# Four-layer graph network with attention and tensor-product messages over edges

A Trainium2 kernel in raw Bass, and a series of changes to it. Each change is traced through the code, then its result is given.

Each of four layers walks the edge chunks in `TURNS` turns of `RING` chunks, with five slots for indices, gathered rows and outputs. For every chunk the pool engine gathers `J - PE_COLS[l][r]` column blocks of node rows from `h_table` by indirect DMA, and the tensor engine produces the other blocks by one-hot matmuls into PSUM tiles, which the vector engine picks out, with `h0_mask` in layers 0, 2 and 3. Layer 0 builds the one-hot tiles on the vector engine, and the scalar engine casts them and stores them in `hots`, from which later layers load them. The vector engine then runs segmented scans over the edges, and after the loop the node rows are gathered, normalised and stored as the next layer's table; the last layer stores to `out` instead. Every order between engines and DMAs comes from counted semaphores, and in this version a `pace` memset guarded by `pause_ended` follows each row gather.

## The inputs

The reference program's inputs, by name, type and shape:

~~~text
x: float32 [12500, 32]
src: int32 [400000]
dst: int32 [400000]
edge_attr_3: float32 [400000, 3]
edge_attr_32: float32 [400000, 32]
edge_attr_5: float32 [400000, 5]
edge_weight1: float32 [400000, 1]
L1_gnn_Wq: float32 [32, 32]
L1_gnn_Wk: float32 [32, 32]
L1_gnn_Wv: float32 [32, 32]
L1_gnn_Wo: float32 [32, 32]
L2_gnn_W: float32 [32, 32]
L3_gnn_W: float32 [6, 8, 8]
~~~

## The kernel

This version passes the check below. Parts that the changes do not touch are left out, as marked.

~~~python
from contextlib import ExitStack
import math
import numpy as np
import concourse.bass as bass
from concourse import mybir
F32 = mybir.dt.float32
I32 = mybir.dt.int32
I16 = mybir.dt.int16
BF16 = mybir.dt.bfloat16
F32R = mybir.dt.float32r
ALU = mybir.AluOpType
ACT = mybir.ActivationFunctionType
AX_X = mybir.AxisListType.X
P = 128
D = 32
G = 4
J = 25
CH = D * J
RING = 5
LAYERS = 4
PT = 14
SH = 9
SINGLE, DIAG = 7, 3
COEFS = SINGLE + DIAG
PRODUCTS = 7
BIG = 1.0e30
FAR = -(2.0 ** 100)
H0 = 14
PE_COLS = ((8, 8, 8, 8, 8), (6, 6, 5, 5, 6), (8, 8, 8, 8, 8), (5, 5, 5, 4, 5))
PACE = 288
PE_MAX = max(max(c) for c in PE_COLS)
BIT_BUFS = (4, 4, 4, 4)
LOOK = (4, 4, 4, 4)
TILE_BUFS = (4, 2, 4, 2)
TILE_BANKS = ((4, 5, 7, 6), (4, 5), (2, 3, 4, 5), (4, 5))
LN_EPS = 1.0e-5
Z_EPS = 1.0e-6
START = 1
H0_BUF = (0, 1, 0, 1, 2)
SPANS = (slice(0, 512), slice(512, CH))
SINGLE_ROWS, SH_ROWS = 3 * G * SINGLE, 3 * G * COEFS
SPREAD_START = PRODUCTS * (RING - 1) + START
TILE_AFTER = (0, 2, 3, 4, 5)
M_COL, Z_COL = D, D + D // 2
LAYER3_TERMS = [(0, 0), (0, 1), (1, 2), (1, 3), (2, 2), (2, 5), (3, 2), (3, 5), (4, 5), (5, 4), (6, 4)]
def gnn_kernel(nc, x_in, src_c, src_pe, dst_c, dst_p, dst_blocks, pattern_c, sh_c, wq, wk, wv, wo, w2, w3,
               c_ones, c_tri, c_group, c_iota, c_half, c_diag, c_sel, c_expand, c_mz, c_coupling, c_target, c_shift, out):
    KT = x_in.shape[1]
    NCH = src_c.shape[0]
    TURNS = NCH // RING
    PIECES = KT // PT
    N_PAD = KT * P
    GE = NCH * CH
    E = G * GE
    PC = PT * D
    H1 = KT // H0
    KEYS = PE_MAX * (NCH + 2)
    assert NCH % RING == 0 and KT % PT == 0 and all(sum(PE_COLS[l]) % b[l] == 0 for l in range(LAYERS) for b in (TILE_BUFS, BIT_BUFS))
    assert all(sum(PE_COLS[l]) % LOOK[l] == 0 and all(n <= m for n, m in zip(PE_COLS[l], PE_COLS[0])) for l in range(LAYERS))
    assert LOOK[0] == TILE_BUFS[0] and all(LOOK[l] == BIT_BUFS[l] for l in range(1, LAYERS))
    h_table = nc.dram_tensor("h_table", [N_PAD, D], F32, kind="Internal").ap()
    q_table = nc.dram_tensor("q_table", [N_PAD, D], F32, kind="Internal").ap()
    q_edges = nc.dram_tensor("q_edges", [E + N_PAD, D], F32, kind="Internal").ap()
    key_rows = nc.dram_tensor("key_rows", [NCH + 2, PE_MAX * P], I16, kind="Internal").ap()
    h0_rows = nc.dram_tensor("h0_rows", [NCH + 2, PE_MAX * P], I16, kind="Internal").ap()
    hots = nc.dram_tensor("hots", [NCH + 3, PE_MAX, P, H1 * P], BF16, kind="Internal").ap()
    keep_flat = nc.dram_tensor("keep_flat", [E], F32, kind="Internal").ap()
    keep_rows = keep_flat.rearrange("(g c k) -> c g k", g=G, c=NCH)
    sh_split = nc.dram_tensor("sh_split", [NCH, 3, G * SINGLE * CH], BF16, kind="Internal").ap()
    diag_split = nc.dram_tensor("diag_split", [NCH, 3, G * DIAG * CH], BF16, kind="Internal").ap()
    sums = nc.dram_tensor("sums", [E, D], F32, kind="Internal").ap()
    attn = nc.dram_tensor("attn", [E, 2 * D], F32, kind="Internal").ap()
# ... lines 73 to 75 left out
    with ExitStack() as ctx:
        def sb(name, shape, dt=F32):
            return ctx.enter_context(nc.sbuf_tensor(name, shape, dt))
        def sem(name):
            return ctx.enter_context(nc.semaphore(name))
        def sems(name, n=RING):
            return [sem(f"{name}{r}") for r in range(n)]
# ... lines 83 to 90 left out
        idx = sb("idx", [P, RING, J], I32)
        first_idx = sb("first_idx", [G, 1], I32)
        first_q = sb("first_q", [G, D])
        rows = sb("rows", [P, RING, CH])
        edge_in = sb("edge_in", [P, RING, CH])
        keep_in = sb("keep_in", [P, RING, CH])
        keeps = [keep_in[:, r, :] for r in range(RING)]
        outs = sb("outs", [P, RING, 2 * CH])
        node_rows = outs[:, :, :].rearrange("p r c -> p (r c)")
        h_parts = sb("h_parts", [P, 2, KT * D], F32R)
        keys = sb("keys", [P, RING, PE_MAX * P], I16)
        h0_of = sb("h0_of", [P, KEYS], I16)
        h0_mask = sb("h0_mask", [P, PE_MAX, H0])
        tile_rows = sb("tile_rows", [P, H0 * D])
        target = sb("target", [P, H1, 2], I16)
        one_hots = [sb(f"one_hot{b}", [P, H1, P], F32R) for b in range(max(LOOK))]
        bit_hots = [sb(f"bit_hot{b}", [P, H1, P], BF16)[:, :, :] for b in range(2)]
        loaded_hots = [keys[:, b, 0:H1 * P].bitcast(BF16).rearrange("p (h n) -> p h n", n=P) for b in range(4)]
        work = sb("work", [P, 14, CH])
        (hT, qT, keep, qh, prod, u, d, Z, ph, O, mz_m, mz, nb, s_sb) = (work[:, k, :] for k in range(14))
        one_hot_lo = work[:, 5:7, :].rearrange("p a c -> p (a c)").bitcast(BF16).rearrange("p (j n) -> p j n", n=P)
        one_hot_hi = work[:, 7:9, :].rearrange("p a c -> p (a c)").bitcast(BF16)[:, 0:J * KT]\
            .rearrange("p (j n) -> p j n", n=KT)
        node_work = work[:, 10:14, :].rearrange("p a c -> p (a c)")[:, 0:6 * PC].rearrange("p (a c) -> p a c", c=PC)
        h_new, nT, nt = node_work[:, 0:2, :], node_work[:, 2:4, :], node_work[:, 4:6, :]
        mx = sb("mx", [P, CH + 1])
        sh_parts = u[:, :].bitcast(BF16)[:, 0:3 * J * COEFS].rearrange("p (k e) -> p k e", k=3)
        sh_rest = d[:, 0:J * COEFS]
        shT = [row[0:SH_ROWS, h * (CH // 2):(h + 1) * (CH // 2)].bitcast(BF16) for row in (u, d, Z) for h in range(2)][0:RING]
        weighted = [qT, qh, prod, ph]
        nb_wide = work[:, 12:14, :].rearrange("p a c -> p (a c)")[:, 0:CH + 1]
        mz_parts = qh[:, 0:3 * P].rearrange("p (a m) -> p a m", m=P)
        h0_width = max(PE_COLS[1]) * P // 2
        h0_keys = [work[0:H0, k, at:at + h0_width].bitcast(I16) for k, at in ((1, 0), (2, 0), (13, CH - h0_width))]
        h0_hots = [work[:, k, at:at + h0_width].bitcast(BF16) for k, at in ((8, 0), (9, 0), (11, CH - h0_width))]
        far = work[:, 9, h0_width:h0_width + H0 * D // 2].bitcast(BF16)
        pace = sb("pace", [P, PACE])
        bit_hots.append(mz[:, CH - H1 * P // 2:CH].bitcast(BF16).rearrange("p (h n) -> p h n", n=P))
        bit_hots.append(nb[:, 0:H1 * P // 2].bitcast(BF16).rearrange("p (h n) -> p h n", n=P))
        spare = work[:, 13, 6 * PC - 3 * CH:CH]
        samples = spare[:, 0:RING * J].bitcast(I32)
        dst_parts = spare[:, RING * J:RING * J + 2 * J].bitcast(I32).rearrange("p (a j) -> p a j", j=J)
        dst_pairs = spare[:, RING * J + 2 * J:RING * J + 4 * J].bitcast(I16).rearrange("p (a j b) -> p a j b", j=J, b=2)
        part_mean = prod[:, KT:5 * KT].rearrange("p (a k) -> p a k", k=KT)
        part_bias = hT[:, 0:4 * KT].rearrange("p (a k) -> p a k", k=KT)
        ones, tri, shift, corner = (mx[:, k * P:(k + 1) * P] for k in range(4))
        in_block = work[:, 5:9, :].rearrange("p a c -> p (a c)")[:, 0:KT * J].rearrange("p (k j) -> p k j", j=J)
        blocks = in_block.bitcast(I32)
        node_id, end = work[:, 9, 0:KT], work[:, 2, 0:KT]
        node_id_int = work[:, 9, KT:2 * KT].bitcast(I32)
        group_ones = sb("group_ones", [P, P])
        iota = sb("iota", [P, P], I16)
        half = sb("half", [P, 3])
        sel = sb("sel", [P, PRODUCTS, P], BF16)
        diag_of = sb("diag_of", [P, 2, J * DIAG])
        staged = [0]
        def stage(parts, *shape):
            n = int(np.prod(shape))
            at, staged[0] = staged[0], staged[0] + n
            flat = node_rows[0:parts, at:at + n]
            return flat if len(shape) == 1 else flat.rearrange("p (a b) -> p a b", b=shape[1])
        sel_f = stage(P, PRODUCTS * P)
# ... lines 153 to 173 left out
        psum = ctx.enter_context(nc.psum_tensor("psum", [P, 8 * 512], F32))
# ... lines 175 to 189 left out
        h0_stored, h0_loaded, h0_hot_made = sem("h0_stored"), sems("h0_loaded", 3), sem("h0_hot_made")
        hots_zeroed, hot_stored, hot_loaded = sem("hots_zeroed"), sems("hot_stored", BIT_BUFS[0]), sems("hot_loaded", 4)
        one_hot_made, one_hot_cast, tile_ready, tile_used, picked = sem("one_hot_made"), sem("one_hot_cast"), sem("tile_ready"), sem("tile_used"), sem("picked")
        rows_used, edge_used, keep_used = sems("rows_used"), sems("edge_used"), sems("keep_used")
# ... lines 194 to 199 left out
        sh_made, sh_stored, shT_loaded = sem("sh_made"), sem("sh_stored"), sems("shT_loaded")
        bcast_ready, weighted_ready, weighted_used = sem("bcast_ready"), sem("weighted_ready"), sem("weighted_used")
        msg_scanned = sem("msg_scanned")
        mask_made = sem("mask_made")
        step = sem("step")
        h_ready, h_stored = sem("h_ready"), sems("h_stored", 2)
        q_ready, q_stored, q_scattered = sem("q_ready"), sem("q_stored"), sem("q_scattered")
        first_loaded, first_gathered, first_stored = sem("first_loaded"), sem("first_gathered"), sem("first_stored")
        node_index_ready, node_gathered = sem("node_index_ready"), sems("node_gathered", PIECES)
        border_loaded = sem("border_loaded")
        prep_lhs, prep_ps = sem("prep_lhs"), sem("prep_ps")
        var_ready, std_ready = sem("var_ready"), sem("std_ready")
        part_in, part_exp = sem("part_in"), sem("part_exp")
        mix_in, mix_ps, mix_out = sem("mix_in"), sem("mix_ps"), sem("mix_out")
        x_ready, x_stored = sem("x_ready"), sem("x_stored")
        pause_begun, pause_ended = sem("pause_begun"), sem("pause_ended")
        block = ctx.enter_context(nc.Block())
        def use(l, t, more=0):
            return t + (l * TURNS + 1 + more)
        def gathers(l, t, r, more=0):
            each = 16 * (J - PE_COLS[l][r])
            return t * each + (each * (1 + more) + (16 * TURNS * (J - PE_COLS[l - 2][r]) if l >= 2 else 0))
        per_turn = [sum(c) for c in PE_COLS]
        def pauses(l, t, r, j):
            before = sum(TURNS * (RING * J - per_turn[k]) for k in range(l))
            return t * (RING * J - per_turn[l]) + (before + sum(J - PE_COLS[l][k] for k in range(r)) + j + START)
        tile_base = [sum(TURNS * per_turn[k] + PE_COLS[k][0] for k in range(l)) for l in range(LAYERS + 1)]
        def first_tile(l, chunk):
            return chunk // RING * per_turn[l] + sum(PE_COLS[l][0:chunk % RING])
        def tiles(l, chunk, which):
            return [first_tile(l, chunk) + q for q in which if q < PE_COLS[l][chunk % RING]]
        def place(l, i):
            chunk = max(c for c in range(3 * RING) if first_tile(l, c) <= i)
            return chunk, i - first_tile(l, chunk)
        one_hot_base = [tile_base[l] + sum(LOOK[0:l]) for l in range(LAYERS + 1)]
        def hots_of(l, t, i):
            chunk, q = place(l, i)
            c = bass.ds(chunk if t is None else t * RING + chunk, 1)
            return hots[c, PE_MAX - PE_COLS[l][chunk % RING] + q, :, :].rearrange("o p n -> (o p) n")
        def stores_of(t, i):
            n = i // BIT_BUFS[0] + 1
            return (n if t is None else t * (per_turn[0] // BIT_BUFS[0]) + n) * 16
        def loads_before(l, b):
            return sum(TURNS * per_turn[k] // BIT_BUFS[k] + (PE_COLS[k][0] + 3 * BIT_BUFS[k] - 2 - b) // BIT_BUFS[k]
                       for k in range(1, l) if b < BIT_BUFS[k])
        def loads_of(l, t, i):
            n = loads_before(l, i % BIT_BUFS[l]) + i // BIT_BUFS[l] + 1
            return (n if t is None else t * (per_turn[l] // BIT_BUFS[l]) + n) * 16
        def tile_no(base, l, t, i):
            return base[l] + i if t is None else t * per_turn[l] + (base[l] + i)
        def keys_use(l, t, chunk):
            n = l * (TURNS + (1 if chunk % RING < 2 else 0)) + chunk // RING + 1
            return n if t is None else t + n
        def h0_use(t, chunk):
            r = chunk % RING
            b = H0_BUF[r]
            n = chunk // RING * H0_BUF.count(b) + H0_BUF[0:r + 1].count(b)
            return b, n if t is None else t * H0_BUF.count(b) + n
        def h0_made(t, chunk):
            return chunk + 1 + START if t is None else t * RING + (chunk + 1 + START)
        def h0_before(t, chunk):
            r = chunk % RING
            back = min(k for k in range(1, RING + 1) if H0_BUF[r - k] == H0_BUF[r])
            return chunk - back + 1 + START if t is None else t * RING + (chunk - back + 1 + START)
        def chunk_no(l, t, r, more=0):
            return t * RING + (l * NCH + r + 1 + more)
        @block.sync
        def _(sp):
# ... lines 268 to 285 left out
            def store_h(n):
                q = n % PIECES
                sp.wait_ge(h_ready, n + 1)
                sp.dma_start(h_table[q * PT * P:(q + 1) * PT * P, :].rearrange("(k p) f -> p k f", p=P),
                             h_new[:, n % 2, :].rearrange("p (k f) -> p k f", f=D)).then_inc(h_stored[n % 2], 16)
# ... lines 291 to 293 left out
            sp.dma_start(key_rows.rearrange("c k -> (c k)").rearrange("(p n) -> p n", p=P), key_i16).then_inc(keys_stored, 16)
            sp.dma_start(h0_rows.rearrange("c k -> (c k)").rearrange("(p n) -> p n", p=P), h0_i16).then_inc(h0_stored, 16)
            def load_keys(l, t, chunk):
                n = PE_COLS[l][chunk % RING] * P
                c = bass.ds(chunk if t is None else t * RING + chunk, 1)
                sp.dma_start(keys[:, chunk % RING, 0:n], key_rows[c, PE_MAX * P - n:PE_MAX * P].broadcast_to([P, n]))\
                    .then_inc(keys_loaded[chunk % RING], 16)
            for l in range(LAYERS):
# ... lines 302 to 311 left out
                with sp.Fori(0, TURNS) as t:
                    for r in range(RING):
# ... lines 314 to 317 left out
                        for g in range(G):
                            sp.dma_start(keeps[r][D * g:D * g + D, :],
                                         keep_rows[c, g, :].broadcast_to([D, CH])).then_inc(keep_loaded[r], 16)
                        if l == 0:
                            sp.wait_ge(edge_used[r], t + START)
# ... lines 323 to 335 left out
                        if l == 0:
                            sp.wait_ge(one_hot_made, tile_no(one_hot_base, l, t, first_tile(l, max(r - 2, 0)) + START))
                            load_keys(l, t, r + 2)
                for r in range(RING):
                    sp.wait_ge(outs_stored[r], 16 * (l + 1) * TURNS + START)
                if l == 1:
                    last = attn_chunks[NCH - 1:NCH, D - 1:3 * D:D, (J - 1) * 2 * D:J * 2 * D]
                    sp.dma_start(border[:, :, :], last.broadcast_to([P, 3, 2 * D])).then_inc(border_loaded, 16)
                else:
                    last = sums_chunks[NCH - 1:NCH, D - 1:3 * D:D, (J - 1) * D:J * D]
                    sp.dma_start(border[:, :, 0:D], last.broadcast_to([P, 3, D])).then_inc(border_loaded, 16)
                for q in range(PIECES):
                    if l < LAYERS - 1:
                        store_h((l + 1) * PIECES + q)
                    if l == 0:
                        sp.wait_ge(q_ready, q + 1)
                        sp.dma_start(q_table[q * PT * P:(q + 1) * PT * P, :].rearrange("(k p) f -> p k f", p=P),
                                     node_rows[:, q * PC:(q + 1) * PC].rearrange("p (k f) -> p k f", f=D)).then_inc(q_stored, 16)
                    if l == LAYERS - 1:
                        sp.wait_ge(x_ready, q + 1)
                        sp.dma_start(out[:, q * PT:(q + 1) * PT, :], xs[:, q * PT:(q + 1) * PT, :]).then_inc(x_stored, 16)
            sp.wait_ge(x_stored, 16 * PIECES)
        @block.gpsimd
        def _(pool):
            pool.sem_inc(pause_ended, START)
            for l in range(LAYERS):
                if l == 0:
                    pool.wait_ge(keep_made, 1)
                if l == 1:
                    pool.wait_ge(q_zeroed, 16 * TURNS)
                    for q in range(PIECES):
                        pool.wait_ge(q_ready, q + 1)
                        for k in range(q * PT, (q + 1) * PT):
                            nc.gpsimd.indirect_dma_start(
                                out=q_edges[:, :], out_offset=bass.IndirectOffsetOnAxis(ap=begin_row[:, k:k + 1], axis=0),
                                in_=node_rows[:, k * D:(k + 1) * D], in_offset=None).then_inc(q_scattered, 16)
                    pool.wait_ge(first_loaded, 16)
                    pool.wait_ge(q_stored, 16 * PIECES)
                    nc.gpsimd.indirect_dma_start(
                        out=first_q[:, :], out_offset=None, in_=q_table[:, :],
                        in_offset=bass.IndirectOffsetOnAxis(ap=first_idx[:, :], axis=0)).then_inc(first_gathered, 16)
                    pool.wait_ge(first_gathered, 16)
                    pool.wait_ge(q_scattered, 16 * KT)
                    pool.dma_start(q_chunks[0, 0:P:D, 0:D], first_q[:, :]).then_inc(first_stored, 16)
                for a in range(2):
                    pool.wait_ge(h_stored[a], 16 * ((PIECES * (l + 1) + 1 - a) // 2))
                pool.wait_ge(parts_ready, PIECES * (l + 1))
                with pool.Fori(0, TURNS) as t:
                    for r in range(RING):
                        pool.wait_ge(rows_used[r], use(l, t, START - 1))
                        pool.wait_ge(idx_loaded[r], use(l, t) * 16)
                        pool.sem_inc(chunk_begun, 1)
                        for j in range(J - PE_COLS[l][r]):
                            nc.gpsimd.indirect_dma_start(
                                out=rows[:, r, j * D:(j + 1) * D], out_offset=None, in_=h_table[:, :],
                                in_offset=bass.IndirectOffsetOnAxis(ap=idx[:, r, j:j + 1], axis=0)).then_inc(rows_gathered[l % 2][r], 16)
                            pool.wait_ge(pause_ended, pauses(l, t, r, j))
                            pool.sem_inc(pause_begun, 1)
                            nc.gpsimd.memset(pace[:, :], 0.0).then_inc(pause_ended, 1)
                if l == 0:
                    pool.wait_ge(block_ready, 1)
                    for k in range(KT):
                        nc.gpsimd.indirect_dma_start(
                            out=blocks[:, k, :], out_offset=None, in_=dst_blocks[:, :],
                            in_offset=bass.IndirectOffsetOnAxis(ap=end_row[:, k:k + 1], axis=0)).then_inc(block_gathered, 16)
                    pool.wait_ge(node_index_ready, 1)
                for r in range(RING):
                    pool.wait_ge(outs_stored[r], 16 * (l + 1) * TURNS + START)
                table, width = (attn, 2 * D) if l == 1 else (sums, D)
                for k in range(KT):
                    nc.gpsimd.indirect_dma_start(
                        out=node_rows[:, k * width:(k + 1) * width], out_offset=None, in_=table[:, :],
                        in_offset=bass.IndirectOffsetOnAxis(ap=end_row[:, k:k + 1], axis=0)).then_inc(node_gathered[k // PT], 16)
        @block.scalar
        def _(act):
            for s in (*outs_stored, msg_scanned, sh_stored):
                act.sem_inc(s, START)
            def std(n):
                act.wait_ge(var_ready, n + 1)
                nc.scalar.activation(ln[:, 2, :], ln[:, 1, :], ACT.Sqrt, bias=eps[:, :], scale=1.0 / D).then_inc(std_ready, 1)
            def mix_copy(n, scale):
                act.wait_ge(mix_ps, n + 1)
                nc.scalar.activation(nT[:, 1, :], node_ps[:, 0:PC], ACT.Copy, scale=scale).then_inc(mix_out, 1)
            def store(l, t, r, chunks, width):
                act.wait_ge(outs_ready[r], use(l, t))
                act.dma_start(chunks[bass.ds(t * RING + r, 1)].rearrange("o p c -> (o p) c"),
                              outs[:, r, 0:width]).then_inc(outs_stored[r], 16)
            def cast_one_hot(l, t, i):
                if l == 0:
                    act.wait_ge(one_hot_made, tile_no(one_hot_base, l, t, i + 1 + START))
                    nc.scalar.activation(one_hots[i % LOOK[l]][:, :, :], bit_hots[i % BIT_BUFS[l]], ACT.Copy).then_inc(one_hot_cast, 1)
                    act.dma_start(hots_of(l, t, i), bit_hots[i % BIT_BUFS[l]].rearrange("p h n -> p (h n)"))\
                        .then_inc(hot_stored[i % BIT_BUFS[l]], 16)
                else:
                    act.wait_ge(hot_loaded[i % BIT_BUFS[l]], loads_of(l, t, i))
                    if t is not None or i >= LOOK[l]:
                        act.wait_ge(tile_ready, tile_no(tile_base, l, t, i + 1 - LOOK[l]))
                    nc.scalar.activation(one_hots[i % LOOK[l]][:, :, :], loaded_hots[i % BIT_BUFS[l]], ACT.Copy).then_inc(one_hot_cast, 1)
                    if t is not None or i > 0:
                        act.wait_ge(one_hot_cast, tile_no(one_hot_base, l, t, i))
                        load_hot(l, t, i + BIT_BUFS[l] - 1)
            def load_hot(l, t, i):
                b = i % BIT_BUFS[l]
                act.dma_start(loaded_hots[b].rearrange("p h n -> p (h n)"), hots_of(l, t, i)).then_inc(hot_loaded[b], 16)
            def load_first(l):
                if l == 1:
                    for b in range(BIT_BUFS[0]):
                        act.wait_ge(hot_stored[b], 16 * ((one_hot_base[1] + BIT_BUFS[0] - 1 - b) // BIT_BUFS[0]))
                    act.wait_ge(one_hot_made, one_hot_base[1] + START)
                else:
# ... lines 446 to 450 left out
            def cast_first(l):
                if l > 0:
                    act.wait_ge(parts_ready, PIECES * (l + 1))
                for i in range(PE_COLS[l][0] + LOOK[l]):
                    cast_one_hot(l, None, i)
            def cast_next(l, t, r, which):
                for i in tiles(l, r + 1, which):
                    cast_one_hot(l, t, i + LOOK[l])
# ... lines 459 to 461 left out
            for c in range(NCH + 1, NCH + 3):
                act.dma_start(hots[c].rearrange("k p n -> p k n"),
                              qT.bitcast(BF16)[:, 0:H1 * P].unsqueeze(1).broadcast_to([P, PE_MAX, H1 * P])).then_inc(hots_zeroed, 16)
            act.wait_ge(keep_made, 1)
            act.dma_start(keep_flat.rearrange("(p n) -> p n", p=P), keep_all).then_inc(keep_stored, 16)
            cast_first(0)
            act.wait_ge(hots_zeroed, 32)
            with act.Fori(0, TURNS) as t:
                act.dma_start(q_edges[bass.ds(t * (RING * P * J), RING * P * J), :].rearrange("(p r a) f -> p r (a f)", p=P, r=RING),
                              qT.unsqueeze(1).broadcast_to([P, RING, CH])).then_inc(q_zeroed, 16)
                for r in range(RING):
                    cast_next(0, t, r, range(PE_MAX))
                    store(0, t, r, sums_chunks, CH)
            load_first(1)
            for q in range(PIECES):
                std(PIECES + q)
                mix_copy(q, float(D) ** -0.5)
            def load_h0(t, chunk):
                b, _ = h0_use(t, chunk)
                c = bass.ds(chunk if t is None else t * RING + chunk, 1)
                n = PE_COLS[1][chunk % RING] * P
                act.dma_start(h0_keys[b][:, 0:n], h0_rows[c, PE_MAX * P - n:PE_MAX * P].broadcast_to([H0, n])).then_inc(h0_loaded[b], 16)
            act.wait_ge(parts_ready, PIECES * 2)
            act.wait_ge(h0_stored, 16)
            act.wait_ge(q_zeroed, 16 * TURNS)
            for chunk in range(2):
                load_h0(None, chunk)
            cast_first(1)
            with act.Fori(0, TURNS) as t:
                for r in range(RING):
                    n = chunk_no(0, t, r)
                    act.wait_ge(h0_hot_made, h0_before(t, r + 2))
                    load_h0(t, r + 2)
                    act.wait_ge(keep_loaded[r], use(1, t) * (16 * G))
                    nc.scalar.activation(nb, keeps[r], ACT.Copy, scale=BIG, bias=-BIG).then_inc(nb_ready, 1)
                    cast_next(1, t, r, range(2))
                    act.wait_ge(rise_ready, n)
# ... lines 499 to 503 left out
                    nc.scalar.activation(u, u, ACT.Exp, scale=-1.0).then_inc(decay_ready, 1)
                    cast_next(1, t, r, range(2, PE_MAX))
                    store(1, t, r, attn_chunks, 2 * CH)
            load_first(2)
# ... lines 508 to 532 left out
        def _(pe):
# ... lines 534 to 539 left out
            def tile_at(base, l, c, i, each):
                return base[l] + i if c is None else c * each + (base[l] + i)
            def gather_tile(l, c, i, each=None):
                b, hot = i % TILE_BUFS[l], i % LOOK[l]
                pe.wait_ge(one_hot_cast, tile_at(one_hot_base, l, c, i + 1, each or PE_COLS[l][0]))
                if c is not None or i >= TILE_BUFS[l]:
                    pe.wait_ge(tile_used, tile_at(tile_base, l, c, i + 1 - TILE_BUFS[l], each or PE_COLS[l][0]))
                if l == 1:
                    chunk, q = place(l, i)
# ... lines 549 to 558 left out
            def gather_first(l):
                pe.wait_ge(parts_ready, PIECES * (l + 1))
                for i in range(PE_COLS[l][0]):
                    gather_tile(l, None, i)
# ... lines 563 to 580 left out
            def mix(n, weight):
                pe.wait_ge(mix_in, n + 1)
                nc.tensor.matmul(node_ps[:, 0:PC], weight[:, :], nT[:, 0, :], start=True, stop=True).then_inc(mix_ps, 1)
# ... lines 584 to 612 left out
            def spread(t, r, n):
                pe.wait_ge(weighted_ready, t * (RING * PRODUCTS) + (r * PRODUCTS + max(n - 1, 0) + START))
                if n == 0:
                    pe.wait_ge(shT_loaded[r], t * 32 + 32)
                for cols in SPANS:
                    last = nc.tensor.matmul(bcast[n % 2][:, cols], sel[0:SH_ROWS, n, :], shT[r][:, cols], start=True, stop=True)
                last.then_inc(bcast_ready, 1)
# ... lines 620 to 641 left out
        def _(v):
# ... lines 643 to 645 left out
            def link(ins):
                steps[0] += 1
                ins.then_inc(step, 1)
                v.wait_ge(step, steps[0])
            def by_edge(ap):
                return ap.rearrange("p (i j) -> p j i", j=J)
            def pairs(ap):
                return ap.rearrange("p a (n b) -> p a n b", b=2)
            def spread_over(ap, n):
                return ap.unsqueeze(2).broadcast_to([P, ap.shape[1], n])
# ... lines 656 to 662 left out
            def parts_of(q):
                return [h_parts[:, k, q * PC:(q + 1) * PC].rearrange("p (f k) -> p k f", f=D) for k in range(2)]
            def layer_norm(n, q):
# ... lines 666 to 678 left out
                nc.vector.scalar_tensor_tensor(out=h.rearrange("p (k f) -> p k f", f=D), in0=xc, scalar=0.0,
                                               in1=spread_over(ln[:, 3, :], D), op0=ALU.max, op1=ALU.mult).then_inc(h_ready, 1)
                v.wait_ge(h_ready, n + 1)
                high, low = parts_of(q)
# ... lines 683 to 707 left out
            def make_one_hot(l, t, i):
# ... lines 709 to 711 left out
                if t is not None or i >= BIT_BUFS[l]:
                    v.wait_ge(one_hot_cast, tile_no(one_hot_base, l, t, i + 1 - BIT_BUFS[l]))
                    v.wait_ge(hot_stored[i % BIT_BUFS[l]], stores_of(t, i - BIT_BUFS[l]))
                nc.vector.tensor_tensor(pairs(bit_hots[i % BIT_BUFS[l]]),
                                        pairs(keys[:, chunk % RING, q * P:(q + 1) * P].unsqueeze(1)).broadcast_to(by_pair),
                                        target[:, :, :].unsqueeze(2).broadcast_to(by_pair), ALU.is_equal).then_inc(one_hot_made, 1)
            def mask_h0(l, t, chunk):
                n = PE_COLS[l][chunk % RING]
                at = chunk * PE_MAX + PE_MAX - n
                of = h0_of[:, bass.ds(at if t is None else t * (RING * PE_MAX) + at, n)]
                nc.vector.tensor_tensor(h0_mask[:, 0:n, :], of.unsqueeze(2).broadcast_to([P, n, H0]),
                                        iota[:, 0:H0].unsqueeze(1).broadcast_to([P, n, H0]), ALU.is_equal).then_inc(mask_made, 1)
            def make_h0_hot(t, chunk):
                b, n = h0_use(t, chunk)
                v.wait_ge(h0_loaded[b], n * 16)
                w = PE_COLS[1][chunk % RING] * P
                nc.vector.tensor_scalar(h0_hots[b][0:H0, 0:w], h0_keys[b][:, 0:w], half[0:H0, 2:3], None, ALU.is_equal).then_inc(h0_hot_made, 1)
            def pick(l, t, i):
                (chunk, q), b = place(l, i), i % TILE_BUFS[l]
# ... lines 731 to 739 left out
                if q == 0:
                    mask_h0(l, t, chunk)
                    v.wait_ge(mask_made, (t * RING if t is not None else 0) + (max(l - 1, 0) * (NCH + 1) + chunk + 1))
                v.wait_ge(tile_ready, tile_no(tile_base, l, t, i + 1))
                if t is not None or tile_base[l] + i > 0:
                    v.wait_ge(picked, tile_no(tile_base, l, t, i))
                nc.vector.tensor_tensor(tile_rows[:, :].rearrange("p (f h) -> p f h", f=D),
                                        banks[TILE_BANKS[l][b]][:, 0:H0 * D].rearrange("p (f h) -> p f h", f=D),
                                        h0_mask[:, q:q + 1, :].broadcast_to([P, D, H0]), ALU.mult).then_inc(tile_used, 1)
                if l == 0:
                    make_one_hot(l, t, i + TILE_BUFS[l])
# ... lines 751 to 754 left out
            def pick_first(l):
                if l == 0:
                    for i in range(TILE_BUFS[l]):
                        make_one_hot(l, None, i)
                for i in range(PE_COLS[l][0]):
                    pick(l, None, i)
            def pick_next(l, t, r, which):
                for i in tiles(l, r + 1, which):
                    pick(l, t, i)
            def wait_rows(l, t, r):
                v.wait_ge(rows_gathered[l % 2][r], gathers(l, t, r))
                v.wait_ge(picked, tile_no(tile_base, l, t, first_tile(l, r + 1)))
# ... lines 767 to 796 left out
            def last_of(ap):
                return ap[:, CH - 1:CH]
# ... lines 799 to 824 left out
            with v.Fori(0, TURNS) as t:
                for r in range(RING):
                    at = [0]
                    def then(ins, r=r, at=at, t=t):
                        at[0] += 1
                        ins.then_inc(step, 1)
                        v.wait_ge(step, t * (RING * per_chunk) + (steps0 + r * per_chunk + at[0]))
                    pick_next(0, t, r, range(2))
                    wait_rows(0, t, r)
# ... lines 834 to 849 left out
            A = [work[:, k, 0:KT] for k in (3, 4, 5, 6, 7, 8, 9)]
# ... lines 851 to 895 left out
            v.wait_ge(node_index_ready, 1)
            def piece(q, width=D, at=0):
                return node_rows[:, q * PT * width:(q + 1) * PT * width].rearrange("p (k f) -> p k f", f=width)[:, :, at:at + D]
            agg = nt[:, 0, :].rearrange("p (k f) -> p k f", f=D)
            part = nt[:, 1, :].rearrange("p (k f) -> p k f", f=D)
            def parts_sum(rows_of_piece, weights):
                link(nc.vector.tensor_tensor(agg, rows_of_piece, spread_over(weights[:, 0, :], D), ALU.mult))
                for g in range(3):
                    link(nc.vector.tensor_tensor(part, spread_over(weights[:, g + 1, :], D),
                                                 border[:, g:g + 1, 0:D].broadcast_to([P, PT, D]), ALU.mult))
                    link(nc.vector.tensor_tensor(agg, agg, part, ALU.add))
            def mixed(n, rows_in, rows_out):
                nc.vector.transpose(nT[:, 0, :], rows_in).then_inc(mix_in, 1)
                v.wait_ge(mix_out, n + 1)
                return nc.vector.transpose(rows_out, nT[:, 1, :])
            def add_h(summand, q):
                high, low = parts_of(q)
                whole = nT[:, 0, :].rearrange("p (k f) -> p k f", f=D)
                link(nc.vector.tensor_tensor(whole, high, low, ALU.add))
                link(nc.vector.tensor_tensor(agg, summand, whole, ALU.add))
            def node_start(l, q):
                if q == 0:
                    v.wait_ge(border_loaded, 16 * (l + 1))
                    v.wait_ge(one_hot_cast, one_hot_base[l + 1])
                v.wait_ge(node_gathered[q], 16 * PT * (l + 1))
                return xs[:, q * PT:(q + 1) * PT, :], slice(q * PT, (q + 1) * PT)
# ... lines 922 to 949 left out
            def attend(t, r):
                at, n = [0], chunk_no(0, t, r)
                row = outs[:, r, :].rearrange("p (j f) -> p j f", j=J)
                def then(ins):
                    at[0] += 1
                    ins.then_inc(step, 1)
                    v.wait_ge(step, t * (RING * per_chunk1) + (steps1 + r * per_chunk1 + at[0]))
                v.wait_ge(keep_loaded[r], use(1, t) * (16 * G))
                then(nc.vector.tensor_tensor_scan(qh_ps, keeps[r], in_ps, last_of(qh_ps), ALU.mult, ALU.add))
                nc.vector.tensor_tensor(prod, qh_ps, hT, ALU.mult).then_inc(prod_ready, 1)
                pick_next(1, t, r, range(2))
                v.wait_ge(nb_ready, n)
# ... lines 962 to 980 left out
            def turn_mz(t, r):
                make_h0_hot(t, r + 2)
                v.wait_ge(mz_made, chunk_no(0, t, r))
                row = outs[:, r, :].rearrange("p (j f) -> p j f", j=J)
                nc.vector.transpose(row[:, :, D:2 * D], by_edge(acc_wide)).then_inc(outs_ready[r], 1)
                v.wait_ge(outs_ready[r], use(1, t))
# ... lines 987 to 999 left out
            for q in range(PIECES):
# ... lines 1001 to 1006 left out
                for g in range(3):
                    link(nc.vector.scalar_tensor_tensor(out=w[:, g + 1, :], in0=part_mask[:, g + 1, ks], scalar=border[:, g, M_COL:M_COL + 1],
                                                        in1=part_bias[:, g + 1, ks], op0=ALU.mult, op1=ALU.add))
                    link(nc.vector.tensor_tensor(top, top, w[:, g + 1, :], ALU.max))
                nc.vector.tensor_tensor(w, w, top.unsqueeze(1).broadcast_to([P, 4, PT]), ALU.subtract).then_inc(part_in, 1)
                v.wait_ge(part_exp, q + 1)
                link(nc.vector.tensor_tensor(w, w, part_mask[:, :, ks], ALU.mult))
# ... lines 1014 to 1025 left out
            def plain_chunk(l, t, r, messages, then):
                v.wait_ge(keep_loaded[r], use(l, t) * (16 * G))
                then(nc.vector.tensor_tensor_scan(acc_wide, keeps[r], messages, last_of(acc_wide), ALU.mult, ALU.add))
                v.sem_inc(keep_used[r], 1)
                v.wait_ge(outs_stored[r], t * 16 + (l * TURNS * 16 + START))
                nc.vector.transpose(outs[:, r, 0:CH], by_edge(acc_wide)).then_inc(outs_ready[r], 1)
                v.wait_ge(outs_ready[r], use(l, t))
# ... lines 1033 to 1036 left out
            with v.Fori(0, TURNS) as t:
                for r in range(RING):
                    at = [0]
                    def then(ins, r=r, at=at, t=t):
                        at[0] += 1
                        ins.then_inc(step, 1)
                        v.wait_ge(step, t * (RING * per_chunk2) + (steps2 + r * per_chunk2 + at[0]))
                    v.wait_ge(edge_loaded[r], use(2, t) * 16)
                    v.wait_ge(sh_stored, t * (32 * RING) + (32 * r + START))
# ... lines 1046 to 1071 left out
            def next_rows(t, r):
                r1, more = (r + 1) % RING, (r + 1) // RING
                v.wait_ge(rows_gathered[1][r1], gathers(3, t, r1, more))
                v.wait_ge(picked, tile_no(tile_base, 3, t, first_tile(3, r + 2)))
                nc.vector.transpose(by_edge(hT), rows[:, r1, :]).then_inc(rows_used[r1], 1)
                v.wait_ge(rows_used[r1], use(3, t, START + more))
            def weigh(t, r, n):
                at = r * PRODUCTS + n
                v.wait_ge(bcast_ready, t * (RING * PRODUCTS) + (at + 1 + SPREAD_START))
                v.wait_ge(weighted_used, t * (RING * PRODUCTS) + (at + START))
                nc.vector.tensor_tensor(weighted[n % 4], bcast[n % 2], hT, ALU.mult).then_inc(weighted_ready, 1)
            def tensor_product(t, r):
                ahead = tiles(3, r + 1, range(PE_MAX))
                for n in range(2, PRODUCTS):
                    if n % 2 == 0:
                        pick(3, t, ahead[n // 2 - 1])
                    weigh(t, r, n)
                for i in ahead[3:]:
                    pick(3, t, i)
                v.wait_ge(weighted_ready, t * (RING * PRODUCTS) + ((r + 1) * PRODUCTS + START))
            def scan_messages(t, r):
                v.wait_ge(weighted_used, t * (RING * PRODUCTS) + ((r + 1) * PRODUCTS + 2 + START))
                v.wait_ge(keep_loaded[r], use(3, t) * (16 * G))
                nc.vector.tensor_tensor_scan(O, keeps[r], acc_wide, last_of(O), ALU.mult, ALU.add).then_inc(msg_scanned, 1)
                v.wait_ge(msg_scanned, t * RING + (r + 1 + START))
                v.sem_inc(keep_used[r], 1)
            def turn_messages(t, r):
                v.wait_ge(outs_stored[r], t * 16 + (3 * TURNS * 16 + START))
                nc.vector.transpose(outs[:, r, 0:CH], by_edge(O)).then_inc(outs_ready[r], 1)
                v.wait_ge(outs_ready[r], use(3, t))
# ... lines 1102 to 1129 left out
def coupling_coefficients():
# ... lines 1131 to 1141 left out
    def complex_cg(l1, l2, l3):
        C = np.zeros((2 * l1 + 1, 2 * l2 + 1, 2 * l3 + 1), np.complex128)
        for m1 in range(-l1, l1 + 1):
            for m2 in range(-l2, l2 + 1):
                if -l3 <= m1 + m2 <= l3:
                    C[m1 + l1, m2 + l2, m1 + m2 + l3] = coefficient(l1, m1, l2, m2, l3, m1 + m2)
        return C
# ... lines 1149 to 1159 left out
    for l1, l2, l3 in ((0, 0, 0), (0, 1, 1), (1, 0, 1), (1, 1, 0), (1, 1, 1), (2, 1, 1)):
        C = np.einsum("ij,kl,mn,ikn->jlm", to_real(l1), to_real(l2), np.conj(to_real(l3)).T, complex_cg(l1, l2, l3)).real
        found.append(((l1, l2, l3), (C / np.linalg.norm(C)).astype(np.float32)))
    return found
def constants(KT):
# ... lines 1165 to 1202 left out
    C = cg[5][1].astype(np.float64)
# ... lines 1204 to 1226 left out
_INS = ("x_in", "src_c", "src_pe", "dst_c", "dst_p", "dst_blocks", "pattern_c", "sh_c", "wq", "wk", "wv", "wo", "w2", "w3",
        "c_ones", "c_tri", "c_group", "c_iota", "c_half", "c_diag", "c_sel", "c_expand", "c_mz", "c_coupling", "c_target", "c_shift")
def laid_out(a):
    n, e = a["x"].shape[0], a["src"].shape[0]
    KT = -(-n // (P * PT)) * PT
    NCH = e // (G * CH)
    assert NCH * G * CH == e and NCH % RING == 0
    def by_chunk(edges):
        return edges.reshape(G, NCH, D, J, -1).transpose(1, 0, 2, 3, 4).reshape(NCH, P, -1)
# ... lines 1236 to 1254 left out
def kernel(**inputs):
# ... lines 1256 to 1260 left out
    args = [nc.dram_tensor(name, a.shape, mybir.dt.from_np(a.dtype), kind="ExternalInput").ap() for name, a in arrays.items()]
    args.append(nc.dram_tensor("out", arrays["x_in"].shape, F32, kind="ExternalOutput").ap())
# ... lines 1263 to 1267 left out
~~~

## The check

Each version is built for the chip and then run in the instruction-level simulator with its race detector on. The run must end, and the outputs must be finite and agree with the reference within bounds. A version can fail by a data race (a PSUM bank conflict among them), a semaphore race, a deadlock, NaN or inf, wrong values, a read of memory that it has not written, or a refusal by the build. The simulator fills memory that was never written with NaN and refuses most reads of bytes that still belong to an earlier tile.

## Change 1, to the kernel above

~~~diff
--- before.py
+++ after.py
@@ -103,7 +103,7 @@
         h0_mask = sb("h0_mask", [P, PE_MAX, H0])
         tile_rows = sb("tile_rows", [P, H0 * D])
         target = sb("target", [P, H1, 2], I16)
-        one_hots = [sb(f"one_hot{b}", [P, H1, P], F32R) for b in range(max(LOOK))]
+        one_hots = [sb(f"one_hot{b}", [P, H1, P], F32R) for b in range(max(TILE_BUFS))]
         bit_hots = [sb(f"bit_hot{b}", [P, H1, P], BF16)[:, :, :] for b in range(2)]
         loaded_hots = [keys[:, b, 0:H1 * P].bitcast(BF16).rearrange("p (h n) -> p h n", n=P) for b in range(4)]
         work = sb("work", [P, 14, CH])
@@ -220,9 +220,6 @@
             each = 16 * (J - PE_COLS[l][r])
             return t * each + (each * (1 + more) + (16 * TURNS * (J - PE_COLS[l - 2][r]) if l >= 2 else 0))
         per_turn = [sum(c) for c in PE_COLS]
-        def pauses(l, t, r, j):
-            before = sum(TURNS * (RING * J - per_turn[k]) for k in range(l))
-            return t * (RING * J - per_turn[l]) + (before + sum(J - PE_COLS[l][k] for k in range(r)) + j + START)
         tile_base = [sum(TURNS * per_turn[k] + PE_COLS[k][0] for k in range(l)) for l in range(LAYERS + 1)]
         def first_tile(l, chunk):
             return chunk // RING * per_turn[l] + sum(PE_COLS[l][0:chunk % RING])
@@ -357,7 +354,6 @@
             sp.wait_ge(x_stored, 16 * PIECES)
         @block.gpsimd
         def _(pool):
-            pool.sem_inc(pause_ended, START)
             for l in range(LAYERS):
                 if l == 0:
                     pool.wait_ge(keep_made, 1)
@@ -389,9 +385,6 @@
                             nc.gpsimd.indirect_dma_start(
                                 out=rows[:, r, j * D:(j + 1) * D], out_offset=None, in_=h_table[:, :],
                                 in_offset=bass.IndirectOffsetOnAxis(ap=idx[:, r, j:j + 1], axis=0)).then_inc(rows_gathered[l % 2][r], 16)
-                            pool.wait_ge(pause_ended, pauses(l, t, r, j))
-                            pool.sem_inc(pause_begun, 1)
-                            nc.gpsimd.memset(pace[:, :], 0.0).then_inc(pause_ended, 1)
                 if l == 0:
                     pool.wait_ge(block_ready, 1)
                     for k in range(KT):
~~~

The change sizes `one_hots` by `max(TILE_BUFS)` and removes the `pauses` function with the pool engine's pause waits, semaphore increments and `pace` memset after each row gather. Two things are to be checked: whether no remaining wait on any engine depends on `pause_begun` or `pause_ended`, and whether back-to-back gathers into `rows` stay ordered by `rows_used`, `idx_loaded` and `rows_gathered` alone.

Apart from their declaration, `pause_begun` is touched by one printed line, `pool.sem_inc(pause_begun, 1)`, and `pause_ended` by three: `pool.sem_inc(pause_ended, START)`, `pool.wait_ge(pause_ended, pauses(l, t, r, j))` and the memset's `then_inc(pause_ended, 1)`. All four stand on the pool queue and all four go, together with `pauses`, so no printed wait is left short of increments. `max(TILE_BUFS)` and `max(LOOK)` are both 4, so `one_hots[i % LOOK[l]]` keeps its four buffers.

Gather `j` writes its own 32 columns, `rows[:, r, j * D:(j + 1) * D]`, so the gathers of one chunk may land in any order. Layer 0 has 25 - 8 = 17 per chunk, each adding 16, and `wait_rows` waits for `gathers(0, t, r)`, which is 272 * (t + 1). Layer 2 shares that semaphore and adds the 272 * `TURNS` already counted.

The next turn cannot add early. The pool first waits for `rows_used[r]`, signalled by the transpose that reads the slot, and for `idx_loaded[r]`. The removed memset wrote only `pace`, which no printed line reads.

Verdict: it passes the check.

Result: the version passed the check.

## Change 2, to the kernel above

This one passes the check and is taken as given; later changes start from it.

~~~diff
--- before.py
+++ after.py
@@ -26,13 +26,13 @@
 BIG = 1.0e30
 FAR = -(2.0 ** 100)
 H0 = 14
-PE_COLS = ((8, 8, 8, 8, 8), (6, 6, 5, 5, 6), (8, 8, 8, 8, 8), (5, 5, 5, 4, 5))
+PE_COLS = ((8, 8, 8, 7, 8), (7, 7, 6, 6, 6), (8, 8, 8, 7, 8), (6, 6, 5, 5, 6))
 PACE = 288
 PE_MAX = max(max(c) for c in PE_COLS)
-BIT_BUFS = (4, 4, 4, 4)
-LOOK = (4, 4, 4, 4)
-TILE_BUFS = (4, 2, 4, 2)
-TILE_BANKS = ((4, 5, 7, 6), (4, 5), (2, 3, 4, 5), (4, 5))
+BIT_BUFS = (3, 4, 3, 4)
+LOOK = (3, 4, 3, 4)
+TILE_BUFS = (3, 2, 3, 2)
+TILE_BANKS = ((4, 5, 7), (4, 5), (3, 4, 5), (4, 5))
 LN_EPS = 1.0e-5
 Z_EPS = 1.0e-6
 START = 1
@@ -125,7 +125,6 @@
         h0_hots = [work[:, k, at:at + h0_width].bitcast(BF16) for k, at in ((8, 0), (9, 0), (11, CH - h0_width))]
         far = work[:, 9, h0_width:h0_width + H0 * D // 2].bitcast(BF16)
         pace = sb("pace", [P, PACE])
-        bit_hots.append(mz[:, CH - H1 * P // 2:CH].bitcast(BF16).rearrange("p (h n) -> p h n", n=P))
         bit_hots.append(nb[:, 0:H1 * P // 2].bitcast(BF16).rearrange("p (h n) -> p h n", n=P))
         spare = work[:, 13, 6 * PC - 3 * CH:CH]
         samples = spare[:, 0:RING * J].bitcast(I32)
@@ -389,9 +388,6 @@
                             nc.gpsimd.indirect_dma_start(
                                 out=rows[:, r, j * D:(j + 1) * D], out_offset=None, in_=h_table[:, :],
                                 in_offset=bass.IndirectOffsetOnAxis(ap=idx[:, r, j:j + 1], axis=0)).then_inc(rows_gathered[l % 2][r], 16)
-                            pool.wait_ge(pause_ended, pauses(l, t, r, j))
-                            pool.sem_inc(pause_begun, 1)
-                            nc.gpsimd.memset(pace[:, :], 0.0).then_inc(pause_ended, 1)
                 if l == 0:
                     pool.wait_ge(block_ready, 1)
                     for k in range(KT):
~~~

## Change 3, on top of change 2

~~~diff
--- before.py
+++ after.py
@@ -211,7 +211,7 @@
         part_in, part_exp = sem("part_in"), sem("part_exp")
         mix_in, mix_ps, mix_out = sem("mix_in"), sem("mix_ps"), sem("mix_out")
         x_ready, x_stored = sem("x_ready"), sem("x_stored")
-        pause_begun, pause_ended = sem("pause_begun"), sem("pause_ended")
+        pause_ended = sem("pause_ended")
         block = ctx.enter_context(nc.Block())
         def use(l, t, more=0):
             return t + (l * TURNS + 1 + more)
@@ -388,6 +388,7 @@
                             nc.gpsimd.indirect_dma_start(
                                 out=rows[:, r, j * D:(j + 1) * D], out_offset=None, in_=h_table[:, :],
                                 in_offset=bass.IndirectOffsetOnAxis(ap=idx[:, r, j:j + 1], axis=0)).then_inc(rows_gathered[l % 2][r], 16)
+                            nc.gpsimd.memset(pace[:, :], 0.0)
                 if l == 0:
                     pool.wait_ge(block_ready, 1)
                     for k in range(KT):
~~~

The change deletes the `pause_begun` semaphore and puts a `pace` memset, with no wait or semaphore increment, after each row gather on the pool engine. Two things are to be checked: whether successive memsets of `pace` count as ordered for the race detector without a semaphore between them, and whether nothing still built refers to `pause_begun` or waits on further `pause_ended` increments.

Every `nc.gpsimd.memset(pace[:, :], 0.0)` writes the same 128 by 288 floats. The first chunk of layer 0 runs 25 - 8 = 17 gathers, each followed by one memset. Between the memsets of j = 0 and j = 1 the pool queue holds only the second gather, which waits for nothing and increments `rows_gathered`. The waits on `rows_used[r]` and `idx_loaded[r]` stand before the loop over `j`, the memset has no `then_inc`, and nothing in the loop waits for it. The Trainium skill (GPSIMD Engine Reference) says that consecutive Pool instructions are no barrier: completion gates only what waits on the instruction's semaphore. The second write of `pace` is therefore unordered against the first.

The version it starts from has no printed line left that uses `pause_begun` beyond its declaration. `pause_ended` keeps `pool.sem_inc(pause_ended, START)` and has no printed waiter, and `pauses` has no printed caller, so this place holds.

On a chip each Q7 core would write zeros to its own 16 partitions in queue order, and no printed line reads `pace`. Only the check's rule is broken, already at j = 1 of the first chunk.

Verdict: it fails with a data race.

Result: the version failed with a data race.

~~~text
RaceCondition: Single-core race (core 0)
WRITE(pace) without proper synchronization with prior op WRITE(pace) which is Pool instruction #6, but this WRITE is only synchronized with Pool instructions through #4.
Prior Instruction I-1039 :  PL Memset out=[dt.float32@pace_set:[[288, 128], [1, 288]]] mode=Const constant=0 
Current Instruction I-1043 :  PL Memset out=[dt.float32@pace_set:[[288, 128], [1, 288]]] mode=Const constant=0 
~~~

## Change 4, on top of change 2

~~~diff
--- before.py
+++ after.py
@@ -211,7 +211,6 @@
         part_in, part_exp = sem("part_in"), sem("part_exp")
         mix_in, mix_ps, mix_out = sem("mix_in"), sem("mix_ps"), sem("mix_out")
         x_ready, x_stored = sem("x_ready"), sem("x_stored")
-        pause_begun, pause_ended = sem("pause_begun"), sem("pause_ended")
         block = ctx.enter_context(nc.Block())
         def use(l, t, more=0):
             return t + (l * TURNS + 1 + more)
@@ -219,9 +218,6 @@
             each = 16 * (J - PE_COLS[l][r])
             return t * each + (each * (1 + more) + (16 * TURNS * (J - PE_COLS[l - 2][r]) if l >= 2 else 0))
         per_turn = [sum(c) for c in PE_COLS]
-        def pauses(l, t, r, j):
-            before = sum(TURNS * (RING * J - per_turn[k]) for k in range(l))
-            return t * (RING * J - per_turn[l]) + (before + sum(J - PE_COLS[l][k] for k in range(r)) + j + START)
         tile_base = [sum(TURNS * per_turn[k] + PE_COLS[k][0] for k in range(l)) for l in range(LAYERS + 1)]
         def first_tile(l, chunk):
             return chunk // RING * per_turn[l] + sum(PE_COLS[l][0:chunk % RING])
@@ -356,7 +352,6 @@
             sp.wait_ge(x_stored, 16 * PIECES)
         @block.gpsimd
         def _(pool):
-            pool.sem_inc(pause_ended, START)
             for l in range(LAYERS):
                 if l == 0:
                     pool.wait_ge(keep_made, 1)
@@ -388,6 +383,7 @@
                             nc.gpsimd.indirect_dma_start(
                                 out=rows[:, r, j * D:(j + 1) * D], out_offset=None, in_=h_table[:, :],
                                 in_offset=bass.IndirectOffsetOnAxis(ap=idx[:, r, j:j + 1], axis=0)).then_inc(rows_gathered[l % 2][r], 16)
+                            nc.gpsimd.memset(pace[:, :], 0.0)
                 if l == 0:
                     pool.wait_ge(block_ready, 1)
                     for k in range(KT):
~~~

The change deletes `pause_begun`, `pause_ended`, `pauses` and the initial increment, and places a bare `pace` memset after each row gather on the pool engine. Two things are to be checked: whether no remaining code on any engine uses the deleted names, and whether repeated writes to `pace` are ordered to the race detector's satisfaction with no semaphore between them.

The version it starts from has already lost the per-gather wait and increments, so the printed uses of the deleted names are the two semaphore declarations, the definition of `pauses`, and `pool.sem_inc(pause_ended, START)`. All of them go in this diff. `pace` and `PACE` stay declared for the new line, so the names resolve and no wait is orphaned.

The new memset stands inside the loop over `j`, after the gather, and always covers `pace[:, :]`, 288 floats on each of 128 partitions. Chunk 0 of layer 0 issues 17 of them, since `J - PE_COLS[0][0]` is 25 - 8. The pool's waits for that chunk, on `rows_used[r]` and `idx_loaded[r]`, come once, ahead of all 17. From j = 0 to j = 1 the queue passes one indirect DMA and no wait, and the memset carries no increment that could be awaited.

The Trainium skill (GPSIMD Engine Reference) states that a Pool instruction's completion does not hold back the next one. The memset of j = 1 thus rewrites `pace` with the earlier write unsynchronised. A chip would not be harmed, because each core rewrites zeros in its own partitions and no printed line reads them, but the race detector demands the order.

Verdict: it fails with a data race.

Result: the version failed with a data race.

~~~text
RaceCondition: Single-core race (core 0)
WRITE(pace) without proper synchronization with prior op WRITE(pace) which is Pool instruction #6, but this WRITE is only synchronized with Pool instructions through #4.
Prior Instruction I-1038 :  PL Memset out=[dt.float32@pace_set:[[288, 128], [1, 288]]] mode=Const constant=0 
Current Instruction I-1042 :  PL Memset out=[dt.float32@pace_set:[[288, 128], [1, 288]]] mode=Const constant=0 
~~~
